# A change to a kernel

A Trainium2 kernel in Tile for eight cores. Each change is traced through the code before it is run; then its result is given, and at the end why.

## The inputs

From the reference program:

~~~python
kernel_name = 'mk_flamingo_gated_d1_seqx_r4_1fc376'
~~~

The reference program's inputs, by name, type and shape, before any split over the cores:

~~~text
x: bfloat16 [16, 128, 1024]
ctx_4096: bfloat16 [16, 128, 1024]
mask_1x1xSxS2_ff0: bfloat16 [1, 1, 128, 128]
g_xattn: bfloat16 [1]
g_ffn: bfloat16 [1]
L0_xattn_q_proj_w: bfloat16 [4096, 1024]
L0_xattn_k_proj_w: bfloat16 [1024, 1024]
L0_xattn_v_proj_w: bfloat16 [1024, 1024]
L0_xattn_o_proj_w: bfloat16 [1024, 4096]
L0_xattn_q_norm_w: bfloat16 [128]
L0_xattn_k_norm_w: bfloat16 [128]
L0_ffn_A: bfloat16 [64, 16, 1024]
L0_ffn_B: bfloat16 [64, 1024, 16]
L0_ffn_Wr: bfloat16 [64, 1024]
~~~

## The kernel

This version passes the check below.

~~~python
from contextlib import ExitStack
from concourse import mybir
from concourse.masks import make_identity
from concourse.replica_groups import get_cc_xor_peer_info
BF = mybir.dt.bfloat16
F32 = mybir.dt.float32
ACT = mybir.ActivationFunctionType
ALU = mybir.AluOpType
X = mybir.AxisListType.X
P = 128
D = 1024
SLOT = 4104
NB = 2
TOK = 256
KVH = 8
REP = 4
HD = 128
NE = 64
RANK = 16
KPE = 2
PDMA = 5
EPS = 1e-5
def input_shard_spec():
    c = ("core_a", "core_b", "hbm")
    return {"x": (c, None, None), "ctx_4096": (c, None, None)}
def kernel(tc, ins, outs):
    nc = tc.nc
    x = ins["x"]
    ctx = ins["ctx_4096"]
    mask = ins["mask_1x1xSxS2_ff0"]
    wq = ins["L0_xattn_q_proj_w"]
    wk = ins["L0_xattn_k_proj_w"]
    wv = ins["L0_xattn_v_proj_w"]
    wo = ins["L0_xattn_o_proj_w"]
    wa = ins["L0_ffn_A"]
    wb = ins["L0_ffn_B"]
    wr = ins["L0_ffn_Wr"]
    out = outs[0]
    pid = nc.sync.partition_id()
    pid_act = nc.scalar.partition_id()
    with ExitStack() as es:
        const = es.enter_context(tc.sbuf_pool(name="const", bufs=1))
        wk2 = es.enter_context(tc.sbuf_pool(name="wk2", bufs=2))
        ring = es.enter_context(tc.sbuf_pool(name="ring", bufs=13, reuse_waits="tile"))
        ps = es.enter_context(tc.psum_pool(name="ps", bufs=1))
        ident = const.tile([P, P], BF, name="ident")
        make_identity(nc, ident[:])
        ones = const.tile([P, 1], BF, name="ones")
        nc.vector.memset(ones[:], 1.0)
        nc.scalar.preload_act_table_set("natural_log_exp_and_others")
        warm = const.tile([P, 512], BF, name="warm")
        nc.vector.memset(warm[:], 0.0)
        for i in range(6):
            pw = ps.tile([P, 512], F32, name="acc", bufs=2)
            nc.tensor.matmul(pw[:], lhsT=warm[:, 0:P], rhs=warm[:], start=True, stop=True)
        ctxT = wk2.tile([P, 8, TOK], BF, name="ch", bufs=1)
        wkT = []
        def slot():
            return ring.tile([P, SLOT], BF, name="w")
        def wchunk(src, t=None, off=0):
            t = slot() if t is None else t
            rows, cols = src.shape
            v = t[:, off:off + rows * cols // P].rearrange("p (c r) -> p c r", r=rows)
            nc.sync.dma_start_transpose(v, src)
            return v
        KCUT = [(r, r + 256) for r in range(0, D, 256)]
        kslots = [slot(), slot()]
        for n, (r0, r1) in enumerate(KCUT):
            if n == 0:
                cn = wk2.tile([P, NB, D], BF, name="cn", bufs=1)
                for b in range(NB):
                    nc.sync.dma_start(cn[:, b, :], ctx[b, :, :])
                kf = wk2.tile([P, 2, D], BF, name="km", bufs=1)
                nc.sync.dma_start(kf[:], wk[r0:r1, :].rearrange("(n p) d -> p n d", p=P))
                wkT.append(kslots[0][:, 0:2048].rearrange("p (c r) -> p c r", r=256))
            else:
                wkT.append(wchunk(wk[r0:r1, :], kslots[r0 // 512], r0 % 512 * 8))
        g2 = const.tile([P, 2], BF, name="g2")
        nc.gpsimd.dma_start(g2[:, 0:1], ins["g_xattn"][:].partition_broadcast(P))
        nc.gpsimd.dma_start(g2[:, 1:2], ins["g_ffn"][:].partition_broadcast(P))
        nw = const.tile([P, 2, HD], BF, name="nw")
        nc.gpsimd.dma_start(nw[:, 0, :], ins["L0_xattn_q_norm_w"][:].partition_broadcast(P))
        nc.gpsimd.dma_start(nw[:, 1, :], ins["L0_xattn_k_norm_w"][:].partition_broadcast(P))
        maskb = const.tile([P, P], BF, name="maskb")
        nc.gpsimd.dma_start(maskb[:], mask[:, :, :, :].rearrange("a b q k -> (a b q) k"))
        vslots = [slot(), slot()]
        wvT = [wchunk(wv[r0:r1, :], vslots[r0 // 512], r0 % 512 * 8) for r0, r1 in KCUT[:2]]
        xb = const.tile([P, NB, D], BF, name="xb")
        nc.sync.dma_start(xb[:], x[:, :, :].rearrange("b t d -> t b d"))
        wvT += [wchunk(wv[r0:r1, :], vslots[1], r0 % 512 * 8) for r0, r1 in KCUT[2:]]
        wqT = []
        for g in range(3):
            n = 256 if g < 2 else 512
            t = slot()
            wqT.append([wchunk(wq[r:r + n, :], t, (r - g * 512) * 8) for r in range(g * 512, (g + 1) * 512, n)])
        wrT = const.tile([P, 8, NE], BF, name="wrT")
        epsb = const.tile([P, 2], F32, name="epsb")
        nc.vector.memset(epsb[:, 0:1], EPS)
        nc.vector.memset(epsb[:, 1:2], EPS * HD)
        def rsqrt_into(dst, src, scale, eps_ap):
            nc.scalar.activation(dst, src, ACT.Ln, scale=scale, bias=eps_ap)
            nc.scalar.activation(dst, dst, ACT.Exp, scale=-0.5)
        es.enter_context(tc.manual_schedule(engines={mybir.EngineType.PE, mybir.EngineType.SP}))
        dve_order = ExitStack()
        dve_order.enter_context(tc.manual_schedule(engines={mybir.EngineType.PE, mybir.EngineType.SP, mybir.EngineType.DVE}))
        kT = const.tile([P, KVH, NB, P], BF, name="kT")
        kn = wk2.tile([P, NB, D], BF, name="km", bufs=1)
        kw = wk2.tile([P, KVH, NB, HD], BF, name="cn", bufs=1)
        v = const.tile([P, NB, D], BF, name="v")
        hT = const.tile([P, 8, TOK], BF, name="hT")
        def k_norm(h, pks):
            rks = []
            for b in range(NB):
                sq = wk2.tile([P, 4, HD], F32, name="ksq")
                nc.scalar.activation(sq[:], pks[b][:], ACT.Square)
                ss = wk2.tile([P, 4], F32, name="kss")
                nc.vector.tensor_reduce(ss[:], sq[:], X, ALU.add)
                rk = wk2.tile([P, 4], F32, name="rk")
                rsqrt_into(rk[:], ss[:], 1.0 / HD, epsb[:, 0:1])
                rks.append(rk)
            for b in range(NB):
                nc.vector.tensor_tensor(
                    kn[:, b, h * 512:(h + 1) * 512].rearrange("p (a b) -> p a b", b=HD), pks[b][:],
                    rks[b][:].unsqueeze(2).to_broadcast([P, 4, HD]), ALU.mult)
            for b in range(NB):
                kv = kn[:, b, h * 512:(h + 1) * 512].rearrange("p (a b) -> p a b", b=HD)
                nc.gpsimd.tensor_tensor(kw[:, h * 4:(h + 1) * 4, b, :], kv,
                                        wqk[:].unsqueeze(1).to_broadcast([P, 4, HD]), ALU.mult)
        def k_T():
            pt = ps.tile([P, KPE, NB, P], BF, name="pt", bufs=1)
            for b in range(NB):
                for g in range(KPE):
                    nc.tensor.transpose(pt[:, g, b, :], kw[:, g, b, :], ident[:])
            nc.vector.tensor_copy(kT[:, 0:KPE, :, :], pt[:])
        def v_proj(q):
            pv = ps.tile([P, NB, 256], F32, name="acc", bufs=2)
            for b in range(NB):
                for i in range(8):
                    nc.tensor.matmul(pv[:, b, :], lhsT=ctxT[:, i, b * P:(b + 1) * P], rhs=wvT[q][:, i, :],
                                     start=(i == 0), stop=(i == 7))
            nc.scalar.copy(v[:, :, q * 256:(q + 1) * 256], pv[:])
        def ln_stats(mv, src):
            st = wk2.tile([P, 2, 6], F32, name="st")
            for i in range(2):
                nc.vector.bn_stats(st[:, i, :], src[:, i * 512:(i + 1) * 512])
            nc.vector.bn_aggr(mv, st[:])
        def ln_apply(src, mv, rs):
            hn = wk2.tile([P, D], BF, name="hn")
            nc.vector.tensor_scalar(hn[:], src, mv[:, 0:1], rs, ALU.subtract, ALU.mult)
            return hn
        def layernorm(src):
            mv = wk2.tile([P, 2], F32, name="mv")
            ln_stats(mv[:], src)
            rs = wk2.tile([P, 1], F32, name="rs")
            rsqrt_into(rs[:], mv[:, 1:2], 1.0, epsb[:, 0:1])
            return ln_apply(src, mv, rs[:])
        def hn_T(hn, dstT_b, tags):
            for n, tag in enumerate(tags):
                pt = ps.tile([P, 4, P], BF, name=tag, bufs=1 if tag in ("pt", "ss") else 2)
                for i in range(4):
                    nc.tensor.transpose(pt[:, i, :], hn[:, (n * 4 + i) * P:(n * 4 + i + 1) * P], ident[:])
                (nc.vector.tensor_copy if n else nc.scalar.copy)(dstT_b[:, n * 4:(n + 1) * 4, :], pt[:])
        for b in range(NB):
            hn_T(cn[:, b, :], ctxT[:, :, b * P:(b + 1) * P], (("pt", "ss"), ("av", "av"))[b])
        for n in range(2):
            hn_T(kf[:, n, :], wkT[0][:, :, n * P:(n + 1) * P], ("sc", "sc") if n else ("acc", "acc"))
        th = const.tile([P, 2], F32, name="th")
        nc.vector.tensor_scalar(th[:], g2[:], 20.0, -20.0, ALU.min, ALU.max)
        nc.scalar.activation(th[:], th[:], ACT.Exp, scale=2.0)
        nc.vector.tensor_scalar(th[:], th[:], 1.0, None, ALU.add)
        nc.vector.reciprocal(th[:], th[:])
        nc.vector.tensor_scalar(th[:], th[:], -2.0, 1.0, ALU.mult, ALU.add)
        wqk = const.tile([P, HD], F32, name="wqk")
        nc.vector.tensor_tensor(wqk[:], nw[:, 0, :], nw[:, 1, :], ALU.mult)
        for h in range(2):
            pks = [ps.tile([P, 4, HD], F32, name=("acc", "sc")[h], bufs=2) for _ in range(NB)]
            for (r0, r1), w in zip(KCUT, wkT):
                if r0 // 512 != h:
                    continue
                n0, n1 = r0 - h * 512, r1 - h * 512
                for b in range(NB):
                    for i in range(8):
                        nc.tensor.matmul(pks[b][:].rearrange("p a b -> p (a b)")[:, n0:n1],
                                         lhsT=ctxT[:, i, b * P:(b + 1) * P], rhs=w[:, i, :],
                                         start=(i == 0), stop=(i == 7))
            k_norm(h, pks)
        for q in range(NB):
            v_proj(q)
        mvx = const.tile([P, NB, 2], F32, name="mvx")
        rsx = const.tile([P, NB], F32, name="rsx")
        for b in range(NB):
            ln_stats(mvx[:, b, :], xb[:, b, :])
            with tc.high_priority():
                rsqrt_into(rsx[:, b:b + 1], mvx[:, b, 1:2], 1.0, epsb[:, 0:1])
        hns = [ln_apply(xb[:, b, :], mvx[:, b, :], rsx[:, b:b + 1]) for b in range(NB)]
        k_T()
        v_proj(2)
        for b in range(NB):
            hn_T(hns[b], hT[:, :, b * P:(b + 1) * P], (("av", "av"), ("ss", "pt"))[b])
        v_proj(3)
        nc.sync.dma_start_transpose(kT[:, KPE:KVH, :, :].rearrange("p g b t -> p (g b) t"),
                                    kw[:, KPE:KVH, :, :].rearrange("p g b d -> p (g b d)"))
        for g in range(3, KVH):
            n = 256 if g == 3 else 512
            t = slot()
            wqT.append([wchunk(wq[r:r + n, :], t, (r - g * 512) * 8) for r in range(g * 512, (g + 1) * 512, n)])
        aT = const.tile([P, KVH * REP, TOK], BF, name="aT")
        pn2 = wk2.tile([P, 2, NB, REP, P], BF, name="cn", bufs=1)
        pT2 = wk2.tile([P, 2, NB, REP * P], BF, name="km", bufs=1)
        qs, rqs, scs, pns, pTs = {}, {}, {}, {}, {}
        def q_head(g, h):
            w = wqT[g][h * len(wqT[g]) // REP]
            c0 = h % (REP // len(wqT[g])) * P
            if h == 0:
                qs[g] = (wk2.tile([P, REP, TOK], BF, name="qT"), wk2.tile([P, REP, TOK], BF, name="q2"))
            qT, q2 = qs[g]
            if h % 2 == 0:
                qs["p"] = ps.tile([P, 2, TOK], F32, name="acc", bufs=2)
            pq = qs["p"]
            for i in range(8):
                nc.tensor.matmul(pq[:, h % 2, :], lhsT=w[:, i, c0:c0 + P], rhs=hT[:, i, :],
                                 start=(i == 0), stop=(i == 7))
            if h % 2:
                with tc.high_priority():
                    nc.scalar.copy(qT[:, h - 1:h + 1, :], pq[:])
                for k in (h - 1, h):
                    nc.gpsimd.tensor_tensor(q2[:, k, :], qT[:, k, :], qT[:, k, :], ALU.mult)
        def q_rms(g):
            q2 = qs[g][1]
            pss = ps.tile([P, NB, REP], F32, name="ss", bufs=1)
            for h in range(REP):
                for b in range(NB):
                    nc.tensor.matmul(pss[:, b, h:h + 1], lhsT=q2[:, h, b * P:(b + 1) * P], rhs=ones[:],
                                     start=True, stop=True)
            rq = wk2.tile([P, NB, REP], F32, name="rq")
            with tc.high_priority():
                rsqrt_into(rq[:], pss[:], 1.0, epsb[:, 1:2])
            rqs[g] = rq
        def scores(g, b):
            sc = ps.tile([P, REP, P], F32, name="sc", bufs=2)
            for h in range(REP):
                nc.tensor.matmul(sc[:, h, :], lhsT=qs[g][0][:, h, b * P:(b + 1) * P], rhs=kT[:, g, b, :],
                                 start=True, stop=True)
            scs[g, b] = sc
        def scaled(g, b):
            sc, rq = scs.pop((g, b)), rqs[g]
            s = wk2.tile([P, REP, P], F32, name="s", bufs=3)
            for h in range(REP):
                nc.vector.scalar_tensor_tensor(s[:, h, :], sc[:, h, :], rq[:, b, h:h + 1], maskb[:],
                                               ALU.mult, ALU.add)
            scs["s", b] = s
        def expd(g, b):
            s = scs.pop(("s", b))
            nm = wk2.tile([P, REP], F32, name="nm")
            nc.vector.tensor_reduce(nm[:], s[:], X, ALU.max, negate=True)
            e = wk2.tile([P, REP, P], BF, name="e", bufs=4)
            sm = wk2.tile([P, REP], F32, name="sm", bufs=4)
            for h in range(REP):
                nc.scalar.activation(e[:, h, :], s[:, h, :], ACT.Exp, bias=nm[:, h:h + 1],
                                     accum_out=sm[:, h:h + 1])
            scs["e", g, b] = e, sm
        def normed(g, b):
            e, sm = scs.pop(("e", g, b))
            rc = wk2.tile([P, REP], F32, name="rc")
            nc.vector.reciprocal(rc[:], sm[:])
            if g < PDMA:
                pn = wk2.tile([P, REP, P], BF, name="pn", bufs=5)
            else:
                pn = pn2[:, g % 2, b, :, :]
            if b:
                nc.gpsimd.tensor_tensor(pn[:, :, :], e[:], rc[:].unsqueeze(2).to_broadcast([P, REP, P]), ALU.mult)
            else:
                for h in range(REP):
                    nc.vector.tensor_scalar(pn[:, h, :], e[:, h, :], rc[:, h:h + 1], None, ALU.mult)
            if g < PDMA:
                pns[g, b] = pn
        def p_T(g, b):
            if g >= PDMA:
                if b == 0:
                    pn, pT = pn2[:, g % 2, :, :, :], pT2[:, g % 2, :, :]
                    nc.sync.dma_start_transpose(pT.rearrange("p b (h t) -> p (b h) t", h=REP),
                                                pn.rearrange("p b h t -> p (b h t)"))
                    for k in range(NB):
                        pTs[g, k] = pT2[:, g % 2, k, :]
                return
            pn = pns.pop((g, b))
            if b == 0:
                pTs["t"] = ps.tile([P, NB, REP * P], BF, name="pt", bufs=1)
            pt = pTs["t"]
            for h in range(REP):
                nc.tensor.transpose(pt[:, b, h * P:(h + 1) * P], pn[:, h, :], ident[:])
            pT = wk2.tile([P, REP * P], BF, name="pT", bufs=3)
            nc.vector.tensor_copy(pT[:], pt[:, b, :])
            pTs[g, b] = pT
        def p_v(g, b):
            pT = pTs.pop((g, b))
            av = ps.tile([P, REP * P], F32, name="av", bufs=2)
            nc.tensor.matmul(av[:], lhsT=v[:, b, g * P:(g + 1) * P], rhs=pT[:, :], start=True, stop=True)
            with tc.high_priority():
                nc.scalar.copy(aT[:, g * REP:(g + 1) * REP, b * P:(b + 1) * P],
                               av[:].rearrange("p (h t) -> p h t", h=REP))
        woT = []
        po = {}
        def o_unit(b, h, w):
            if w == 0:
                po[b, h] = ps.tile([P, 512], F32, name=("acc", "sc")[b], bufs=2)
            for c in range(4):
                nc.tensor.matmul(po[b, h][:], lhsT=aT[:, w * 4 + c, b * P:(b + 1) * P],
                                 rhs=woT[w][:, c, h * 512:(h + 1) * 512],
                                 start=(w == 0 and c == 0), stop=(w == 7 and c == 3))
        o0 = [(0, h, w) for h in range(2) for w in range(4)]
        for b, w in [(0, 4), (0, 5), (1, 0), (1, 1), (0, 6), (0, 7)]:
            o0 += [(b, 0, w), (b, 1, w)]
        o1 = [(1, h, w) for h in range(2) for w in range(2, 8)]
        def load_wo(g):
            woT.append(wchunk(wo[:, g * 512:(g + 1) * 512]))
        for h in range(REP):
            q_head(0, h)
        toT, toV, toD, toV2 = [], [], [], []
        DELAY = 2
        for g in range(KVH + 1):
            if g < PDMA:
                load_wo(g)
            elif g == PDMA + 2:
                load_wo(PDMA + 1)
            def fill(n):
                if g + 1 < KVH:
                    q_head(g + 1, n)
                else:
                    o_unit(*o0.pop(0))
            fill(0)
            if toV:
                p_v(*toV.pop(0))
            if g < KVH:
                scores(g, 0)
            fill(1)
            if toV:
                p_v(*toV.pop(0))
            if g < KVH:
                q_rms(g)
                scores(g, 1)
            for b in range(NB):
                fill(2 + b)
                if toT:
                    toV.append(toT.pop(0))
                    p_T(*toV[-1])
                if b == 0 and g < KVH:
                    scaled(g, 0)
            if g < KVH:
                expd(g, 0)
                scaled(g, 1)
            if 1 <= g <= KVH:
                normed(g - 1, 1)
                (toD if g > PDMA else toT).extend([(g - 1, 0), (g - 1, 1)])
            if g < KVH:
                expd(g, 1)
            if 1 <= g <= KVH:
                normed(g - 1, 0)
            if g == KVH:
                fill(0)
                p_v(*toV2.pop(0))
                p_v(*toV2.pop(0))
            if toD:
                for k in toD:
                    p_T(*k)
                toV2 += toD
                toD.clear()
                if g == PDMA + 1:
                    load_wo(PDMA)
        load_wo(KVH - 1)
        dve_order.close()
        for n in range(8):
            if n in (5, 7):
                p_v(*toV2.pop(0))
                p_v(*toV2.pop(0))
            if n < 7:
                fill(0)
        while o0:
            fill(0)
        waT = [wchunk(wa[:, :, h * 512:(h + 1) * 512].rearrange("k r d -> (k r) d")) for h in range(2)]
        nc.sync.dma_start_transpose(wrT[:], wr[:, :])
        x1 = const.tile([P, NB, D], F32, name="x1")
        h2T = wk2.tile([P, 8, TOK], BF, name="ch", bufs=1)
        def x1_ln(b):
            for h in range(2):
                sl = slice(h * 512, (h + 1) * 512)
                nc.vector.scalar_tensor_tensor(x1[:, b, sl], po[b, h][:], th[:, 0:1], xb[:, b, sl], ALU.mult, ALU.add)
            with tc.high_priority():
                return layernorm(x1[:, b, :])
        hn0 = x1_ln(0)
        nc.sync.dma_start_transpose(h2T[:, :, 0:P], hn0[:])
        bt = []
        def load_b(q, halves=2):
            t = slot()
            src = wb[:, q * 256:(q + 1) * 256, :].rearrange("k d r -> k (d r)")
            nc.sync.dma_start(t[0::2, 8:8 + 4096], src)
            if halves == 2:
                nc.sync.dma_start(t[1::2, 0:4096], src)
            bt.append(t[:, 8:SLOT].rearrange("p (d r) -> p d r", r=RANK))
            return t, src
        for q in range(3):
            load_b(q)
        mine = wk2.tile([P, NB, D], BF, name="km", bufs=1)
        def router(b):
            pr = ps.tile([P, NE], F32, name="ss", bufs=1)
            for i in range(8):
                nc.tensor.matmul(pr[:], lhsT=h2T[:, i, b * P:(b + 1) * P], rhs=wrT[:, i, :], start=(i == 0), stop=(i == 7))
            s0 = wk2.tile([P, NE], F32, name="s0")
            nc.vector.tensor_copy(s0[:], pr[:])
            m1 = wk2.tile([P, 8], F32, name="m1")
            nc.vector.max(m1[:], s0[:])
            s1 = wk2.tile([P, NE], F32, name="s1")
            nc.vector.match_replace(s1[:], m1[:], s0[:], -3.0e38)
            m2 = wk2.tile([P, 8], F32, name="m2")
            nc.vector.max(m2[:], s1[:])
            s2 = wk2.tile([P, NE], F32, name="s2")
            nc.vector.match_replace(s2[:], m2[:], s1[:], -3.0e38)
            sel = wk2.tile([P, NE], F32, name="sel")
            nc.vector.tensor_tensor(sel[:], s2[:], s0[:], ALU.is_lt)
            nm1 = wk2.tile([P, 1], F32, name="nm1")
            nc.vector.tensor_scalar(nm1[:], m1[:, 0:1], -1.0, None, ALU.mult)
            eg = wk2.tile([P, NE], F32, name="eg")
            nc.scalar.activation(eg[:], s0[:], ACT.Exp, bias=nm1[:])
            gs = wk2.tile([P, NE], F32, name="gs")
            gsum = wk2.tile([P, 1], F32, name="gsum")
            nc.vector.scalar_tensor_tensor(gs[:], eg[:], 1.0, sel[:], ALU.mult, ALU.mult, accum_out=gsum[:])
            gd = wk2.tile([P, NE, 2], BF, name="gd")
            nc.vector.tensor_copy(gd[:], gs[:].unsqueeze(2).to_broadcast([P, NE, 2]))
            fs = wk2.tile([P, 1], F32, name="fs")
            nc.vector.reciprocal(fs[:], gsum[:])
            nc.vector.tensor_scalar(fs[:], fs[:], th[:, 1:2], 2.0, ALU.mult, ALU.mult)
            return gd, fs
        def gate_T(gd):
            pg = ps.tile([P, D], BF, name="av", bufs=2)
            nc.tensor.transpose(pg[:, 0:P], gd[:].rearrange("p k h -> p (k h)"), ident[:])
            gT = wk2.tile([P, P], BF, name="gT")
            nc.scalar.copy(gT[:], pg[:, 0:P])
            return gT
        def ffn_a(b, j, m, tag, mid=None):
            ph = ps.tile([P, m, P], F32, name=tag, bufs=1 if tag == "pt" else 2)
            for jj in range(m):
                for i in range(8):
                    nc.tensor.matmul(ph[:, jj, :], lhsT=waT[i // 4][:, i % 4, j + jj::8],
                                     rhs=h2T[:, i, b * P:(b + 1) * P], start=(i == 0), stop=(i == 7))
                if jj == 0 and mid:
                    mid()
            return j, m, ph
        def gated(hg, part, gT):
            j0, m, ph = part
            for q in range(0, m, 2):
                nc.vector.tensor_tensor(hg[:, j0 + q:j0 + q + 2, :], ph[:, q:q + 2, :],
                                        gT[:].unsqueeze(1).to_broadcast([P, 2, P]), ALU.mult)
        for n, u in enumerate(o1):
            o_unit(*u)
            if n == 8:
                gd, fs0 = router(0)
        hn1 = x1_ln(1)
        nc.sync.dma_start_transpose(h2T[:, :, P:TOK], hn1[:])
        b3, b3_src = load_b(3, 1)
        PIECES = [(0, d, 256) for d in range(0, D, 256)] + \
            [(1, d, 256) for d in range(0, D, 256)]
        ebuf = [slot() for _ in range(4)]
        every = [ebuf[b * 2 + d0 // 512][:, d0 % 512 * 8:(d0 % 512 + n) * 8].rearrange("p (r f) -> p r f", r=8)
                 for b, d0, n in PIECES]
        cc = es.enter_context(tc.collective(replica_groups=[list(range(8))], shared_outs=every, sems=len(PIECES) + 1))
        sent = cc.sems[len(PIECES)]
        nc.gpsimd.dma_start(b3[1::2, 0:4096], b3_src)
        def ffn_b(k, hg, fs):
            b, d0, n = PIECES[k]
            pb = ps.tile([P, 512], F32, name="sc", bufs=2)
            for j in range(8):
                nc.tensor.matmul(pb[:, 0:n], lhsT=hg[:, j, :], rhs=bt[d0 // 256][:, d0 % 256:d0 % 256 + n, j],
                                 start=(j == 0), stop=(j == 7))
            sl = slice(d0, d0 + n)
            nc.vector.scalar_tensor_tensor(mine[:, b, sl], pb[:, 0:n], fs[:], x1[:, b, sl], ALU.mult, ALU.add)
            for arm in tc.SwitchCoreId([mybir.EngineType.Pool], n=512):
                base = arm.logical - arm.logical % 8
                peers = [get_cc_xor_peer_info(base + r, r, node_id_4=arm.node_id_4) for r in range(1, 8)]
                r = arm.logical % 8
                if r:
                    to = peers[r - 1]
                    cc.remote_dma(every[k][:, r, :], mine[:, b, sl], remote_sem=cc.sems[k], local_sem=sent, pid=to.peer_pid,
                                  routing_id=to.peer_routing_id, dma_engine_mask=to.peer_dma_mask)
                    if k == len(PIECES) - 1:
                        cc.wait_inc(sent, len(PIECES) * bin(to.peer_dma_mask).count("1"),
                                    acquire_for_writing=[mine[:]], block_collective=True)
                else:
                    if k == 0:
                        cc.wait_entry_barrier(synchronizes=every)
                    cc.wait_inc(cc.sems[k], sum(bin(q.peer_dma_mask).count("1") for q in peers), acquire=[every[k]])
            ov = out[:, :, :].rearrange("(r b) p d -> p r b d", b=NB)
            nc.scalar.dma_start(out=ov[:, 0, b, sl], in_=mine[:, b, sl], cond=(pid_act == 0))
            nc.sync.dma_start(out=ov[:, 1:8, b, sl], in_=every[k][:, 1:8, :], cond=(pid == 0))
        def ffn_h(b, gd, between):
            hg = wk2.tile([P, 8, P], BF, name="hg")
            gT = []
            parts = [ffn_a(b, 0, 4, "acc"), ffn_a(b, 4, 2, "acc", lambda: gT.append(gate_T(gd)))]
            between()
            parts.append(ffn_a(b, 6, 2, "pt"))
            for p in parts:
                gated(hg, p, gT[0])
            return hg
        hg0 = ffn_h(0, gd, lambda: None)
        for k in range(3):
            ffn_b(k, hg0, fs0)
        gd, fs1 = router(1)
        hg1 = ffn_h(1, gd, lambda: ffn_b(3, hg0, fs0))
        for k in range(4, len(PIECES)):
            ffn_b(k, hg1, fs1)
~~~

## The check

Each version is built for the chip and then run in the instruction-level simulator with its race detector on. The run must end, and the outputs must be finite and agree with the reference within bounds. A version can fail by a data race, a semaphore race, a deadlock, NaN or inf, wrong values, a read of memory that it has not written, or a refusal by the build. The simulator fills memory that was never written with NaN and refuses most reads of bytes that still belong to an earlier tile. Tile gives a tile its slot at its first write; tiles of one tag take their slots in the order in which the code first writes them, while other ready work may be reordered; a deadlock over slots is found when the kernel is built. The race detector takes semaphore waits and drains, with what follows from them, as order. Queue order serves between TensorE's matmuls and transposes, except in the row-tile case below; on another engine it does not order a compute instruction's write after an earlier compute instruction's read, whatever the distance. It also counts as data races, when nothing orders them, two engines on one PSUM bank and 32-partition quadrant, reads included; two matmuls from different row tiles of one tiling mode into one bank and quadrant; and two Pool instructions in which different Q7 cores both read or both write the same 16 partitions, the cores being counted from each operand's start partition. A wait on an engine's compute instruction covers its earlier compute instructions. Most reads of SBUF or PSUM bytes last written under another tensor's name are refused, padding included.

## Change 1, to the kernel above

~~~diff
--- before.py
+++ after.py
@@ -9,7 +9,7 @@
 X = mybir.AxisListType.X
 P = 128
 D = 1024
-SLOT = 4104
+SLOT = 4096
 NB = 2
 TOK = 256
 KVH = 8
@@ -18,7 +18,7 @@
 NE = 64
 RANK = 16
 KPE = 2
-PDMA = 5
+PDMA = 4
 EPS = 1e-5
 def input_shard_spec():
     c = ("core_a", "core_b", "hbm")
@@ -309,9 +309,9 @@
                                  rhs=woT[w][:, c, h * 512:(h + 1) * 512],
                                  start=(w == 0 and c == 0), stop=(w == 7 and c == 3))
         o0 = [(0, h, w) for h in range(2) for w in range(4)]
-        for b, w in [(0, 4), (0, 5), (1, 0), (1, 1), (0, 6), (0, 7)]:
+        for b, w in [(0, 4), (0, 5), (1, 0), (1, 1), (0, 6), (1, 2), (0, 7)]:
             o0 += [(b, 0, w), (b, 1, w)]
-        o1 = [(1, h, w) for h in range(2) for w in range(2, 8)]
+        o1 = [(1, h, w) for h in range(2) for w in range(3, 8)]
         def load_wo(g):
             woT.append(wchunk(wo[:, g * 512:(g + 1) * 512]))
         for h in range(REP):
@@ -321,8 +321,8 @@
         for g in range(KVH + 1):
             if g < PDMA:
                 load_wo(g)
-            elif g == PDMA + 2:
-                load_wo(PDMA + 1)
+            elif g == KVH - 1:
+                load_wo(KVH - 2)
             def fill(n):
                 if g + 1 < KVH:
                     q_head(g + 1, n)
@@ -341,6 +341,9 @@
                 scores(g, 1)
             for b in range(NB):
                 fill(2 + b)
+                if b == 0 and g == KVH - 1:
+                    p_v(*toV2.pop(0))
+                    p_v(*toV2.pop(0))
                 if toT:
                     toV.append(toT.pop(0))
                     p_T(*toV[-1])
@@ -365,16 +368,14 @@
                     p_T(*k)
                 toV2 += toD
                 toD.clear()
-                if g == PDMA + 1:
-                    load_wo(PDMA)
+                if g < KVH - 1:
+                    load_wo(g - 1)
         load_wo(KVH - 1)
         dve_order.close()
-        for n in range(8):
-            if n in (5, 7):
-                p_v(*toV2.pop(0))
-                p_v(*toV2.pop(0))
-            if n < 7:
-                fill(0)
+        for n in range(7):
+            fill(0)
+        while toV2:
+            p_v(*toV2.pop(0))
         while o0:
             fill(0)
         waT = [wchunk(wa[:, :, h * 512:(h + 1) * 512].rearrange("k r d -> (k r) d")) for h in range(2)]
@@ -390,16 +391,12 @@
         hn0 = x1_ln(0)
         nc.sync.dma_start_transpose(h2T[:, :, 0:P], hn0[:])
         bt = []
-        def load_b(q, halves=2):
+        for q in range(4):
             t = slot()
-            src = wb[:, q * 256:(q + 1) * 256, :].rearrange("k d r -> k (d r)")
-            nc.sync.dma_start(t[0::2, 8:8 + 4096], src)
-            if halves == 2:
-                nc.sync.dma_start(t[1::2, 0:4096], src)
-            bt.append(t[:, 8:SLOT].rearrange("p (d r) -> p d r", r=RANK))
-            return t, src
-        for q in range(3):
-            load_b(q)
+            nc.sync.dma_start(t[0:64, 0:4096], wb[:, q * 256:(q + 1) * 256, :].rearrange("k d r -> k (d r)"))
+            tv = t[:, 0:4096].rearrange("p (d r) -> p d r", r=RANK)
+            nc.scalar.copy(tv[64:128, :, 0:8], tv[0:64, :, 8:16])
+            bt.append(tv)
         mine = wk2.tile([P, NB, D], BF, name="km", bufs=1)
         def router(b):
             pr = ps.tile([P, NE], F32, name="ss", bufs=1)
@@ -424,15 +421,15 @@
             gs = wk2.tile([P, NE], F32, name="gs")
             gsum = wk2.tile([P, 1], F32, name="gsum")
             nc.vector.scalar_tensor_tensor(gs[:], eg[:], 1.0, sel[:], ALU.mult, ALU.mult, accum_out=gsum[:])
-            gd = wk2.tile([P, NE, 2], BF, name="gd")
-            nc.vector.tensor_copy(gd[:], gs[:].unsqueeze(2).to_broadcast([P, NE, 2]))
+            gd = wk2.tile([P, 2, NE], BF, name="gd")
+            nc.vector.tensor_copy(gd[:], gs[:].unsqueeze(1).to_broadcast([P, 2, NE]))
             fs = wk2.tile([P, 1], F32, name="fs")
             nc.vector.reciprocal(fs[:], gsum[:])
             nc.vector.tensor_scalar(fs[:], fs[:], th[:, 1:2], 2.0, ALU.mult, ALU.mult)
             return gd, fs
         def gate_T(gd):
             pg = ps.tile([P, D], BF, name="av", bufs=2)
-            nc.tensor.transpose(pg[:, 0:P], gd[:].rearrange("p k h -> p (k h)"), ident[:])
+            nc.tensor.transpose(pg[:, 0:P], gd[:].rearrange("p h k -> p (h k)"), ident[:])
             gT = wk2.tile([P, P], BF, name="gT")
             nc.scalar.copy(gT[:], pg[:, 0:P])
             return gT
@@ -440,7 +437,7 @@
             ph = ps.tile([P, m, P], F32, name=tag, bufs=1 if tag == "pt" else 2)
             for jj in range(m):
                 for i in range(8):
-                    nc.tensor.matmul(ph[:, jj, :], lhsT=waT[i // 4][:, i % 4, j + jj::8],
+                    nc.tensor.matmul(ph[:, jj, :], lhsT=waT[i // 4][:, i % 4, :].rearrange("p (k h j) -> p h k j", h=2, j=8)[:, :, :, j + jj],
                                      rhs=h2T[:, i, b * P:(b + 1) * P], start=(i == 0), stop=(i == 7))
                 if jj == 0 and mid:
                     mid()
@@ -456,7 +453,6 @@
                 gd, fs0 = router(0)
         hn1 = x1_ln(1)
         nc.sync.dma_start_transpose(h2T[:, :, P:TOK], hn1[:])
-        b3, b3_src = load_b(3, 1)
         PIECES = [(0, d, 256) for d in range(0, D, 256)] + \
             [(1, d, 256) for d in range(0, D, 256)]
         ebuf = [slot() for _ in range(4)]
@@ -464,7 +460,6 @@
                  for b, d0, n in PIECES]
         cc = es.enter_context(tc.collective(replica_groups=[list(range(8))], shared_outs=every, sems=len(PIECES) + 1))
         sent = cc.sems[len(PIECES)]
-        nc.gpsimd.dma_start(b3[1::2, 0:4096], b3_src)
         def ffn_b(k, hg, fs):
             b, d0, n = PIECES[k]
             pb = ps.tile([P, 512], F32, name="sc", bufs=2)
@@ -491,19 +486,19 @@
             ov = out[:, :, :].rearrange("(r b) p d -> p r b d", b=NB)
             nc.scalar.dma_start(out=ov[:, 0, b, sl], in_=mine[:, b, sl], cond=(pid_act == 0))
             nc.sync.dma_start(out=ov[:, 1:8, b, sl], in_=every[k][:, 1:8, :], cond=(pid == 0))
-        def ffn_h(b, gd, between):
+        def ffn_h(b, gd):
             hg = wk2.tile([P, 8, P], BF, name="hg")
             gT = []
             parts = [ffn_a(b, 0, 4, "acc"), ffn_a(b, 4, 2, "acc", lambda: gT.append(gate_T(gd)))]
-            between()
             parts.append(ffn_a(b, 6, 2, "pt"))
             for p in parts:
                 gated(hg, p, gT[0])
             return hg
-        hg0 = ffn_h(0, gd, lambda: None)
+        hg0 = ffn_h(0, gd)
         for k in range(3):
             ffn_b(k, hg0, fs0)
         gd, fs1 = router(1)
-        hg1 = ffn_h(1, gd, lambda: ffn_b(3, hg0, fs0))
+        ffn_b(3, hg0, fs0)
+        hg1 = ffn_h(1, gd)
         for k in range(4, len(PIECES)):
             ffn_b(k, hg1, fs1)
~~~

### Trace

1. Hunks in order.
- SLOT 4104→4096: `ring` tile width. PDMA 5→4: head group 4 moves from the PE transpose to the SP transpose through `pn2`/`pT2`.
- `o0`/`o1`: unit (1,h,2) moves from `o1` to `o0`.
- `load_wo` calls are rescheduled on SP.
- A pair of `p_v(*toV2.pop(0))` is added at g == 7, and the tail loop is rewritten.
- `bt`: one DMA to partitions 0-63, plus an ACT copy to partitions 64-127.
- `gd` becomes [P,2,NE], and `gate_T` follows it.
- `ffn_a` takes an (h,k)-ordered `lhsT`.
- `load_b(3, 1)` and its Pool DMA are removed.
- `between` is removed; `ffn_b(3, ...)` now runs before `ffn_h(1, gd)`.

2. Does any slice exceed 4096? `wchunk` takes `rows * cols // P`: 512*1024/128 = 4096 for a full q or wo slot, and for a half slot the offset is 2048 with length 2048. `wa` gives 1024*512/128 = 4096. `ebuf` has d0 % 512 = 256, so 2048 to 4096. `bt` uses `t[:, 0:4096]`. All fit, and the pool shrinks.

3. Are the `woT` indices in order? g = 0..3 append 0..3. At g = 4 the extension still goes to `toT`, since `g > PDMA` is false, so `toD` is empty and nothing loads. At g = 5 `toD` holds (4,0),(4,1), and `load_wo(g - 1)` appends 4. At g = 6 it appends 5. At g = 7 the `elif` appends 6, and `g < KVH - 1` is false at its end. After the loop comes 7. The list index equals the column group throughout.

4. Do `pn2` and `pT2` collide? Groups 4,5,6,7 use halves 0,1,0,1.
- g = 5: `normed(4,·)`, then the DMA into `pT2[:,0]`. g = 6: group 5 into half 1.
- g = 7: after `fill(2)` at b == 0, `toV2` is (4,0),(4,1),(5,0),(5,1), so the pops run `p_v` of group 4. Later in the same trip `p_T(6,0)` rewrites half 0, after those readers in code order.
- g = 8: the two pops run group 5, then `p_T(7,0)` rewrites half 1. Left are (6,·),(7,·), taken by `while toV2`.
- `pTs` keys: each (g,k) is set by `p_T(g,0)` and popped once.
- `normed(6,·)` overwrites `pn2[:,0]` at g = 7, after the group 4 transpose was issued. That is an ordinary tile dependency, which Tile tracks.

The order of uses is right.

5. Does group 3 still reach `aT` through PE? `toT` gets (3,0),(3,1) at g = 4; `p_T` follows at g = 5 from `pns`, and `p_v` at g = 6. `toV` is empty from then on, so nothing is stranded.

6. Does any output unit read `aT` too early? `o0` has 8 + 14 = 22 entries. g = 7 consumes 0-3, which are (0,0,w0..3). g = 8 consumes 4-8: four fills plus one under `if g == KVH`. Entry 8 is (0,0,4), and group 4 came at g = 7. The seven tail fills take 9-15: (0,1,4), both halves of (0,5), (1,0) and (1,1). Group 5 came at g = 8 before the tail. Then `while toV2` makes groups 6 and 7, and entries 16-21 are (0,6), (1,2), (0,7). Then `o1` runs w = 3..7 for each h: every w of b = 1 appears once, `start` at w 0 and `stop` at w 7. `o1` has 10 units, so `n == 8` still defines `gd, fs0`.

7. PSUM: `po[0,h]` takes both `acc` buffers, `po[1,h]` both `sc` buffers; each is 2 KiB, one bank apiece. The open groups are in different banks, so no `start` clears another group's bits; the Trainium skill puts that clearing at one bank by the written quadrants. The `av` tiles for the extra `p_v` calls are evacuated by `nc.scalar.copy`, which waits for nothing later on PE.

8. Can the ring deadlock? First-write order: k 2, v 2, q 8, which is 12; wo0 is 13th. wo1, wo2, wo3, wo4 can follow k0, k1, v0, v1; wo5, wo6, wo7 follow q0, q1, q2; wa0, wa1 follow q3, q4; bt0..bt2 follow q5..q7. bt3 is the 26th tile and needs wo0. wo0's last readers are (1,h,0), entries 12-13 of `o0`, ahead of all of `o1`. The SP queue reaches bt3 after the `hn0` transpose, which needs (0,h,7), entries 20-21, so it depends on nothing after itself. The `hn1` transpose follows in SP order and needs `o1`, which needs no bt. The four `ebuf` tiles follow wo1..wo4; the last of these is read by (1,1,4) in `o1`, again before. No cycle.

9. SP against PE in the late groups: the DMA for group 4 precedes `load_wo(4)`, the group 5 DMA, `load_wo(5)` and `load_wo(6)`. PE waits at g = 7 for the group 4 DMA, which needs `normed(4,·)` from g = 5. `load_wo(6)` needs only the q1 slot, long released. The group 6 DMA waits for `p_v(4,·)`, earlier on PE. These all point backwards.

10. The bt bytes: who writes what `ffn_b` reads? `rhs=bt[...][:, d:d+n, j]`, j 0..7, all 128 partitions. Partitions 0-63 come from the DMA, r = 0..15. Partitions 64-127 columns 0:8 come from `nc.scalar.copy(tv[64:128, :, 0:8], tv[0:64, :, 8:16])`. Columns 8:16 above are never written, but j never reaches 8. Both writes go to the same tile `t`, so the names match.

11. Is that ACT copy legal? Both operands are SBUF bf16 [64,256,8], starting at partitions 0 and 64, with dim 0 stepping one row. The ScalarE page bars nothing here; the Trainium skill does not say outright that ACT may move 0-63 to 64-127, but the starts are quadrant-aligned and the span fits. Input and output columns are disjoint. It waits for the DMA as a tile read. ACT is not under manual order, and its only inputs are the SP loads of step 8, so it closes no loop.

12. Values: partition p = h*64 + k must carry r = h*8 + j. For `ffn_a`, column k*16 + h*8 + j is viewed as `p h k j` and indexed at `j + jj`, giving [P,2,64] with steps 8 and 16: 128 columns in (h,k) order. `gd` broadcast over h and flattened `p (h k)` transposes to the same order. Partition 64 + k of `bt`, column j, holds r = 8 + j. The three agree.

13. Is the `lhsT` legal? It has one partition dim plus two element dims, within the 4-D layout that the SBUF page of the Trainium skill gives an operand; the old one had a single step of 8. Whether the builder wants a flat free axis is not shown; the free count 128 matches `ph[:, jj, :]`.

14. Collective part: the removed Pool DMA filled odd partitions of b3, now done by the ACT copy; no semaphore of `cc` was tied to it. `ffn_b(3, hg0, fs0)` still comes fourth among the pieces, so sends stay in k order and the final `wait_inc` count is unchanged. `gd` is rebound before `ffn_h(1, gd)`, and `fs0` is intact.

15. Weighing: no ordering, index, slot or layout fault was found. The riskiest new access is the read of `bt` on partitions 64-127, closed by the `nc.scalar.copy` line; the residual risk is a builder objection to the two-dim `lhsT` or to the partition-shifting copy. The forecast is a pass.

Verdict before the run: it passes the check (chance of passing: 83 in 100).

### Result

The version was refused by the build.

~~~text
AssertionError: matmul: the stationary operand (lhsT) lowers to [[4096, 128], [8, 2], [16, 64]], which must be a [K, M] pattern with exactly one free dimension (got 3 dims including the partition dim); slice or rearrange lhsT so its free dims merge (the compiler back end: "RHS AP can only have one free dimension")
~~~

## Trying a fix

The build refuses the stationary operand of the `ffn_a` matmul. In its pattern 4096 is the row of a ring slot and 128 its partitions; [8, 2] is h, [16, 64] is k. Column `k*16 + h*8 + j` taken in (h, k) order goes up by 16 through 64 experts, then back to start 8 further on, so the two free dims cannot merge. The old `j + jj::8` merged because k was outermost. The changed `lhsT=` line set this off. Step 13 left the point open. A repair must supply one-step stationary operands yet leave h*64 + k on the output partitions, since `gd` and the copied `bt` rows use that order. Each h alone is 64 columns of step 16, so one accumulation per h into its own half of `ph` does it, keeping the single load and the ACT copy.

~~~diff
--- before.py
+++ after.py
@@ -437,7 +437,9 @@
             ph = ps.tile([P, m, P], F32, name=tag, bufs=1 if tag == "pt" else 2)
             for jj in range(m):
-                for i in range(8):
-                    nc.tensor.matmul(ph[:, jj, :], lhsT=waT[i // 4][:, i % 4, :].rearrange("p (k h j) -> p h k j", h=2, j=8)[:, :, :, j + jj],
-                                     rhs=h2T[:, i, b * P:(b + 1) * P], start=(i == 0), stop=(i == 7))
+                for h in range(2):
+                    for i in range(8):
+                        nc.tensor.matmul(ph[h * 64:(h + 1) * 64, jj, :],
+                                         lhsT=waT[i // 4][:, i % 4, h * 8 + j + jj::16],
+                                         rhs=h2T[:, i, b * P:(b + 1) * P], start=(i == 0), stop=(i == 7))
                 if jj == 0 and mid:
                     mid()
~~~

The slice starts at most at 15 and steps 16 through 1024 columns, so it always holds 64 columns in one free dim. The outputs start at partitions 0 and 64 and cover whole quadrants, so each `start` clears only its own half of the bank, where earlier columns are already complete. Both halves use all 128 input rows, hence one row tile. Left are a builder objection to 64-column outputs and faults that the refusal hid, such as the ACT copy or the rescheduled slots. A pass is likely. Chance of passing: 80 in 100.

The patched version passed the check.

The run confirms that the builder takes 64 columns of step 16 as a stationary operand, and that both halves land in `ph` correctly in the simulator; the patched version was not run on a chip. The patch cures the fault and adds no ordering. It gives up the single 128-column matmul: `ffn_a` now issues 128 matmuls for each `b` instead of 64. Reordering the columns of `waT` beforehand would be another place.

## Why change 1 failed

The deciding rule is the builder's own, quoted in its refusal: a stationary operand has one partition dim and exactly one free dim. Two dims merge into one only if the outer step equals the inner step times the inner count. Here that product is 16*64 = 1024, against an outer step of 8.

Before the change the gate order was k-major, so all 128 columns were walked by a single step of 8 and the rule was met.

On a chip. The build refuses this version, so no program exists and nothing reaches a chip.

The trace in hindsight. Step 13 had the operand in hand and did not settle it. Step 12 had worked out the steps 8 and 16; step 13 counted them as two element dims, then leaned on the 4-D layout of a general operand and left open whether the builder wants a flat free axis for the stationary one. The matching free count of 128 was offered as support, though a count says nothing about merging.

The printed code gave a hint: the other matmuls pass `lhsT` as contiguous columns, and the replaced line kept one step of 8. Multiplying the inner step by the inner count would have shown that the two dims cannot collapse.

Step 15 named the operand as a residual risk yet ranked the read of `bt` above it, and its forecast of a pass was false. The other half of that residual, the partition-shifting ACT copy of step 11, stands in the patched version for all four `bt` tiles and passed with it.

To carry over. When a change reorders the columns of a matmul's `lhsT` by a view, write out its step and count pairs and check that the free dims merge into one: the outer step must equal the inner step times the inner count.
